# A change to a kernel

A Trainium2 kernel in Tile for eight cores. Each change is traced through the code before it is run; then its result is given, and at the end why.

## The inputs

From the reference program:

~~~python
kernel_name = 'mk_xattn_ffn_d1_seqx_r4_e00080'
~~~

The reference program's inputs, by name, type and shape, before any split over the cores:

~~~text
x: bfloat16 [16, 256, 512]
ctx_2048: bfloat16 [16, 256, 512]
L0_xattn_ssm_kernel: bfloat16 [32, 512]
L0_xattn_D: bfloat16 [32]
L0_ffn_gate_w: bfloat16 [512, 8]
L0_ffn_w_gate: bfloat16 [8, 512, 352]
L0_ffn_w_up: bfloat16 [8, 512, 352]
L0_ffn_w_down: bfloat16 [8, 352, 512]
L0_ffn_sw_gate: bfloat16 [512, 704]
L0_ffn_sw_up: bfloat16 [512, 704]
L0_ffn_sw_down: bfloat16 [704, 512]
~~~

## The kernel

This version passes the check below.

~~~python
import concourse.bass as bass
import concourse.tile as tile
from concourse import mybir
from concourse.libnrt import PhysicalAddress, get_dma_mask_from_physical, logical_to_physical_core_id
from concourse.masks import make_identity
BF = mybir.dt.bfloat16
F32 = mybir.dt.float32
I32 = mybir.dt.int32
U32 = mybir.dt.uint32
ACT = mybir.ActivationFunctionType
OP = mybir.AluOpType
AX = mybir.AxisListType
ET = mybir.EngineType
AXES = ("core_a", "core_b", "hbm")
EPS = 1e-5
def input_shard_spec():
    return {
        "x": (None, AXES, None),
        "ctx_2048": (None, AXES, None),
        "L0_xattn_ssm_kernel": (AXES, None),
        "L0_xattn_D": (AXES,),
    }
def with_ap(ap, dims, extra=0):
    return bass.AP(ap.tensor, ap.offset + extra, [list(ap.ap[0])] + [list(d) for d in dims])
def kernel(tc, ins, outs):
    nc = tc.nc
    x, ctx = ins["x"], ins["ctx_2048"]
    kern, Dv = ins["L0_xattn_ssm_kernel"], ins["L0_xattn_D"]
    gw = ins["L0_ffn_gate_w"]
    wg, wu, wd = ins["L0_ffn_w_gate"], ins["L0_ffn_w_up"], ins["L0_ffn_w_down"]
    sg, su, sd = ins["L0_ffn_sw_gate"], ins["L0_ffn_sw_up"], ins["L0_ffn_sw_down"]
    out = outs[0]
    import contextlib
    with contextlib.ExitStack() as es:
        P = es.enter_context(tc.sbuf_pool(name="persist", bufs=1))
        W = es.enter_context(tc.sbuf_pool(name="weights", bufs=1))
        dram = es.enter_context(tc.tile_pool(name="dram", bufs=1, space=bass.MemoryType.DRAM))
        C = 104
        xt = [P.tile([128, 512], BF, name=f"xt{h}") for h in range(4)]
        ct = [P.tile([128, 512], BF, name=f"ct{h}") for h in range(4)]
        kpad = dram.tile([4, 640], BF, name="kpad")
        zt = P.tile([4, 128], BF, name="zt")
        nc.vector.memset(zt[:], 0.0)
        H = P.tile([128, 4, 512], BF, name="H")
        dcol = P.tile([128, 4], BF, name="dcol")
        def load(eng, dst, src, h):
            eng.dma_start(out=dst[h][:], in_=src[:, h * 8:(h + 1) * 8, :].rearrange("b j l -> j b l"))
        nc.sync.dma_start(out=kpad[:, 128:640], in_=kern[:, :])
        nc.scalar.dma_start(out=kpad[:, 0:128], in_=zt[:])
        k0 = kpad[0:1, 128:640]
        load(nc.sync, ct, ctx, 0)
        load(nc.sync, xt, x, 0)
        load(nc.sync, ct, ctx, 1)
        mhalf = P.tile([128, 1], F32, name="mhalf")
        nc.vector.memset(mhalf[:], -0.5)
        warm = P.tile([128, 1], F32, name="warm")
        nc.scalar.activation(out=warm[:], in_=mhalf[:], func=ACT.Silu)
        nc.scalar.dma_start(out=H[:, 0, :], in_=bass.AP(k0.tensor, k0.offset - 127, [[1, 128], [1, 512]]))
        nc.scalar.dma_start(out=H[:, 1:4, :], in_=bass.AP(k0.tensor, k0.offset + 640 - 127, [[1, 128], [640, 3], [1, 512]]))
        nc.sync.dma_start(out=dcol[:], in_=bass.AP(Dv[:].tensor, Dv[:].offset, [[0, 128], [1, 4]]))
        load(nc.sync, xt, x, 1)
        for h in (2, 3):
            load(nc.sync, ct, ctx, h)
            load(nc.sync, xt, x, h)
        ident = P.tile([128, 128], BF, name="ident")
        make_identity(nc, ident[:])
        anti = P.tile([128, 128], BF, name="anti")
        nc.gpsimd.memset(anti[:], 0.0)
        nc.gpsimd.affine_select(out=anti[:], in_=anti[:], pattern=[[1, 128]], compare_op=OP.not_equal,
                                fill=1.0, base=-127, channel_multiplier=1)
        dcolf = P.tile([128, 4], F32, name="dcolf")
        nc.vector.tensor_copy(dcolf[:], dcol[:])
        dd = P.tile([128, 4, 128], BF, name="dd")
        def mkdd(h):
            nc.vector.tensor_scalar(out=dd[:, h, :], in0=ident[:], scalar1=dcolf[:, h:h + 1], scalar2=None, op0=OP.mult)
        gws = W.tile([128, 4, 8], BF, name="gws")
        nc.sync.dma_start(out=gws[:], in_=gw[:, :].rearrange("(k p) e -> p k e", p=128))
        sgw = W.tile([128, 4, 704], BF, name="sgw")
        suw = W.tile([128, 4, 704], BF, name="suw")
        sdw = W.tile([128, 6, 512], BF, name="sdw")
        nc.sync.dma_start(out=sgw[:], in_=sg[:, :].rearrange("(k p) f -> p k f", p=128))
        nc.sync.dma_start(out=suw[:], in_=su[:, :].rearrange("(k p) f -> p k f", p=128))
        nc.sync.dma_start(out=sdw[:, 0:5, :], in_=sd[0:640, :].rearrange("(k p) f -> p k f", p=128))
        nc.sync.dma_start(out=sdw[64:128, 5, :], in_=sd[640:704, :])
        wgs, wus, wds, wdt = [], [], [], []
        WG = W.tile([128, 8, 4, 352], BF, name="WG")
        WU = W.tile([128, 8, 4, 352], BF, name="WU")
        WD = W.tile([128, 8, 3, 512], BF, name="WD")
        for e in range(8):
            nc.sync.dma_start(out=WG[:, e], in_=wg[e].rearrange("(k p) f -> p k f", p=128))
            nc.sync.dma_start(out=WU[:, e], in_=wu[e].rearrange("(k p) f -> p k f", p=128))
            nc.sync.dma_start(out=WD[:, e, 0:2, :], in_=wd[e][0:256, :].rearrange("(k p) f -> p k f", p=128))
            nc.sync.dma_start(out=WD[32:128, e, 2, :], in_=wd[e][256:352, :])
            wgs.append(WG[:, e]); wus.append(WU[:, e]); wds.append(WD[:, e])
        iotaf = P.tile([128, 256], F32, name="iotaf")
        nc.gpsimd.iota(iotaf[:], pattern=[[1, 256]], base=0, channel_multiplier=0, allow_small_or_imprecise_dtypes=True)
        iota0 = P.tile([128, 256], BF, name="iota0")
        iota1 = P.tile([128, C], BF, name="iota1")
        pcol = P.tile([128, 1], F32, name="pcol")
        nc.gpsimd.iota(pcol[:], pattern=[[0, 1]], base=0, channel_multiplier=1, allow_small_or_imprecise_dtypes=True)
        ones = P.tile([128, 128], BF, name="ones")
        nc.vector.memset(ones[:], 1.0)
        tri = P.tile([128, 128], BF, name="tri")
        nc.gpsimd.affine_select(out=tri[:], in_=ones[:], pattern=[[1, 128]], compare_op=OP.is_gt,
                                fill=0.0, base=0, channel_multiplier=-1)
        io8 = P.tile([128, 2, 8], F32, name="io8")
        nc.gpsimd.iota(io8[:], pattern=[[0, 2], [1, 8]], base=0, channel_multiplier=0, allow_small_or_imprecise_dtypes=True)
        ebase = P.tile([128, 2, 8], F32, name="ebase")
        nc.vector.memset(ebase[:], 2.718281828459045)
        Rm = []
        for g in range(2):
            r = P.tile([128, 2, 8, 4], BF, name=f"Rm{g}")
            for h in range(2):
                nc.vector.memset(r[:, h, :, 1:2], 128.0 * h)
            Rm.append(r)
        stat = P.tile([128, 8, 6], F32, name="stat")
        mv = P.tile([128, 8, 2], F32, name="mv")
        ve = P.tile([128, 8, 1], F32, name="ve")
        rstd = P.tile([128, 8, 1], F32, name="rstd")
        def ln_a(i, src):
            nc.vector.bn_stats(out=stat[:, i, :], in_=src)
            nc.vector.bn_aggr(out=mv[:, i, :], in_=stat[:, i, :])
            nc.vector.tensor_scalar(out=ve[:, i, :], in0=mv[:, i, 1:2], scalar1=EPS, scalar2=None, op0=OP.add)
            nc.gpsimd.tensor_tensor(out=rstd[:, i, :], in0=ve[:, i, :], in1=mhalf[:], op=OP.pow)
        def ln_b(i, src, dst):
            nc.vector.tensor_scalar(out=dst, in0=src, scalar1=mv[:, i, 0:1], scalar2=rstd[:, i, :],
                                    op0=OP.subtract, op1=OP.mult)
        x2 = [P.tile([128, 512], F32, name=f"x2_{h}") for h in range(4)]
        xn = [P.tile([128, 512], BF, name=f"xn{h}") for h in range(4)]
        xnT = [P.tile([128, 4, 256], BF, name=f"xnT{g}") for g in range(2)]
        fin = [P.tile([128, 512], BF, name=f"fin{h}") for h in range(4)]
        comb = [P.tile([128, 2, 8], F32, name=f"comb{g}") for g in range(2)]
        combo = [P.tile([128, 2, 8], F32, name=f"combo{g}") for g in range(2)]
        posm = [P.tile([128, 2, 8], F32, name=f"posm{g}") for g in range(2)]
        flag = P.tile([128, 2], F32, name="flag")
        flagi = P.tile([128, 1], I32, name="flagi")
        ps = es.enter_context(tc.psum_pool(name="ps", bufs=6))
        pacc = es.enter_context(tc.psum_pool(name="pacc", bufs=2))
        F = es.enter_context(tc.sbuf_pool(name="ffn", bufs=2))
        aes = contextlib.ExitStack()
        A = aes.enter_context(tc.sbuf_pool(name="att", bufs=2))
        def lo6(m):
            return 64 if m == 5 else 0
        def lo3(m):
            return 0
        def bank(name="bank"):
            return ps.tile([128, 512], F32, name="bank", tag="bank")
        def bankT():
            return ps.tile([128, 1024], BF, name="bankT", tag="bank")
        G = [P.tile([128, 512], BF, name=f"G{h}") for h in range(4)]
        kTs, qTs, kvs, Ys = {}, {}, {}, {}
        def toep(h):
            gp = bank()
            nc.tensor.matmul(gp[:, 0:128], lhsT=ident[:], rhs=dd[:, h, :], start=True, stop=False)
            nc.tensor.matmul(gp[:, 0:128], lhsT=anti[:], rhs=H[:, h, 0:128], start=False, stop=True)
            nc.tensor.matmul(gp[:, 128:512], lhsT=anti[:], rhs=H[:, h, 128:512], start=True, stop=True)
            nc.scalar.copy(out=G[h][:], in_=gp[:])
        def wrapT(src, dst):
            tp = bankT()[:, 0:512].rearrange("p (l a b) -> p l a b", l=4, a=8)
            for l in range(4):
                nc.tensor.transpose(tp[:, l].rearrange("p a b -> p (a b)"), src[:, l * 128:(l + 1) * 128], ident[:])
            nc.scalar.copy(out=dst[:, :, 0:8, :], in_=tp)
            nc.vector.tensor_copy(dst[:, :, 8:12, :], dst[:, :, 0:4, :])
        qn = {}
        def tk(h):
            kTs[h] = A.tile([128, 4, 12, 16], BF, name="kT", bufs=4)
            wrapT(ct[h][:], kTs[h])
        def qa(h):
            ln_a(h, xt[h][:])
        def qb(h):
            qn[h] = A.tile([128, 512], BF, name="q")
            ln_b(h, xt[h][:], qn[h][:])
        def tq(h):
            qTs[h] = A.tile([128, 4, 12, 16], BF, name="qT", bufs=4)
            wrapT(qn[h][:], qTs[h])
        def kvf(h, parts=1):
            kv = kvs[h] = A.tile([128, 4, 5, 128], BF, name="kv")
            kb = kTs[h][:]
            n = 4 // parts
            for i in range(parts):
                nc.vector.tensor_tensor(
                    out=kv[:, i * n:(i + 1) * n], in0=with_ap(kb, [[192, n], [0, 5], [1, 128]], extra=i * n * 192),
                    in1=with_ap(kb, [[192, n], [16, 5], [1, 128]], extra=i * n * 192), op=OP.mult)
        def conv(h):
            kv = kvs[h]
            Y = Ys[h] = A.tile([128, 4, 5, 128], BF, name="Y")
            B = bank()
            Bv = B[:].rearrange("p (l f) -> p l f", l=4)
            for lt in range(4):
                Aps = bank()
                for mt in range(lt + 1):
                    d = lt - mt
                    lw = G[h][:, d * 128:(d + 1) * 128]
                    nc.tensor.matmul(Aps[:], lhsT=lw, rhs=kv[:, mt, 0:4, :], start=(mt == 0), stop=(mt == lt))
                    nc.tensor.matmul(Bv[:, lt, 0:64], lhsT=lw, rhs=kv[:, mt, 4, 0:64], start=(mt == 0), stop=(mt == lt))
                nc.scalar.copy(out=Y[:, lt, 0:4, :].rearrange("p a b -> p (a b)"), in_=Aps[:])
            nc.scalar.copy(out=Y[:, :, 4, 0:64], in_=Bv[:, :, 0:64])
        Zs, Os = {}, {}
        def zA(h):
            qT, Y = qTs[h], Ys[h]
            Zp = A.tile([128, 4, 5, 128], BF, name="Zp")
            nc.vector.tensor_tensor(out=Zp[:, :, 0:4, :], in0=with_ap(qT[:], [[192, 4], [16, 4], [1, 128]]), in1=Y[:, :, 0:4, :], op=OP.mult)
            nc.vector.tensor_tensor(out=Zp[:, :, 4, :].rearrange("p l (r f) -> p l r f", r=2),
                                    in0=with_ap(qT[:], [[192, 4], [64, 2], [1, 64]], extra=64),
                                    in1=with_ap(Y[:], [[640, 4], [0, 2], [1, 64]], extra=512), op=OP.mult)
            Zs[h] = [Zp, None]
        def zB(h):
            qT, Y = qTs[h], Ys[h]
            Zn = A.tile([128, 4, 3, 8, 16], BF, name="Zn")
            Yv = Y[:].rearrange("p l d (j b) -> p l d j b", b=16)
            for d in (1, 2, 3):
                nc.vector.tensor_tensor(out=Zn[:, :, d - 1, d:8, :], in0=qT[:, :, 0:8 - d, :], in1=Yv[:, :, d, 0:8 - d, :], op=OP.mult)
                nc.vector.tensor_tensor(out=Zn[:, :, d - 1, 0:d, :], in0=qT[:, :, 8 - d:8, :], in1=Yv[:, :, d, 8 - d:8, :], op=OP.mult)
            Zs[h][1] = Zn
        def o(h):
            Zp, Zn = Zs[h]
            O = Os[h] = pacc.tile([128, 512], F32, name="acc") if h < 3 else bank()
            for lt in range(4):
                for e in range(8):
                    lw = Zp[:, lt, e, :] if e < 5 else Zn[:, lt, e - 5].rearrange("p a b -> p (a b)")
                    nc.tensor.matmul(O[:, lt * 128:(lt + 1) * 128], lhsT=lw, rhs=ident[:], start=(e == 0), stop=(e == 7))
        def fx(h):
            nc.vector.tensor_tensor(out=x2[h][:], in0=Os[h][:], in1=xt[h][:], op=OP.add)
            ln_a(4 + h, x2[h][:])
        def xnf(h):
            ln_b(4 + h, x2[h][:], xn[h][:])
        def xT(h):
            tp = bankT()[:, 0:512].rearrange("p (l a) -> p l a", l=4)
            for l in range(4):
                nc.tensor.transpose(tp[:, l], xn[h][:, l * 128:(l + 1) * 128], ident[:])
            nc.scalar.copy(out=xnT[h // 2][:, :, (h % 2) * 128:(h % 2 + 1) * 128], in_=tp)
        idw = {}
        Ss = {}
        R = [dict() for _ in range(2)]
        def logits(g):
            rp = R[g]["rp"] = bank()
            lg = rp[:, 0:16].rearrange("p (h e) -> p h e", h=2)
            for h in range(2):
                for k in range(4):
                    nc.tensor.matmul(lg[:, h, :], lhsT=xnT[g][:, k, h * 128:(h + 1) * 128], rhs=gws[:, k, :], start=(k == 0), stop=(k == 3))
        def rtop(g):
            lg = R[g]["rp"][:, 0:16].rearrange("p (h e) -> p h e", h=2)
            ls = F.tile([128, 2, 8], F32, name="ls")
            nc.vector.tensor_copy(ls[:], lg)
            mx = R[g]["mx"] = F.tile([128, 2, 8], F32, name="mx")
            mi = F.tile([128, 2, 8], U32, name="mi")
            for h in range(2):
                nc.vector.max(out=mx[:, h, :], in_=ls[:, h, :])
            ex = R[g]["ex"] = F.tile([128, 2, 8], F32, name="ex")
            nc.vector.tensor_tensor(out=ex[:], in0=mx[:], in1=mx[:, :, 0:1].to_broadcast([128, 2, 8]), op=OP.subtract)
            nc.gpsimd.tensor_tensor(out=ex[:], in0=ebase[:], in1=ex[:], op=OP.pow)
            for h in range(2):
                nc.vector.max_index(mi[:, h, :], mx[:, h, :], ls[:, h, :])
            mif = F.tile([128, 2, 2], F32, name="mif")
            nc.vector.tensor_copy(mif[:], mi[:, :, 0:2])
            ohs = R[g]["ohs"] = []
            for k in range(2):
                oh = F.tile([128, 2, 8], F32, name=f"oh{k}")
                nc.vector.tensor_tensor(out=oh[:], in0=io8[:], in1=mif[:, :, k:k + 1].to_broadcast([128, 2, 8]), op=OP.is_equal)
                ohs.append(oh)
            M = R[g]["M"] = F.tile([128, 2, 8], BF, name="M")
            nc.vector.tensor_tensor(out=M[:], in0=ohs[0][:], in1=ohs[1][:], op=OP.add)
        def ranks(g):
            rp, M = R[g]["rp"], R[g]["M"]
            rk = rp[:, 32:48].rearrange("p (h e) -> p h e", h=2)
            nc.tensor.matmul(rk[:, 0, :], lhsT=tri[:], rhs=M[:, 0, :], start=True, stop=True)
            nc.tensor.matmul(rk[:, 1, :], lhsT=ones[:], rhs=M[:, 0, :], start=True, stop=False)
            nc.tensor.matmul(rk[:, 1, :], lhsT=tri[:], rhs=M[:, 1, :], start=False, stop=True)
            nc.tensor.matmul(rp[:, 64:72], lhsT=ones[:], rhs=M[:, 0, :], start=True, stop=False)
            nc.tensor.matmul(rp[:, 64:72], lhsT=ones[:], rhs=M[:, 1, :], start=False, stop=True)
            nc.vector.scalar_tensor_tensor(out=posm[g][:], in0=rk, scalar=1.0, in1=M[:], op0=OP.add, op1=OP.mult)
            nc.vector.tensor_reduce(out=flag[:, g:g + 1], in_=rp[:, 64:72], op=OP.max, axis=AX.X)
            Ss[g] = F.tile([128, 2, 8, C], BF, name="S")
        def selS(g, e):
            eng = nc.vector if (g == 0 and e < 2) else nc.gpsimd
            for h in range(2):
                eng.tensor_scalar(out=Ss[g][:, h, e, :], in0=iota1[:], scalar1=posm[g][:, h, e:e + 1], scalar2=None, op0=OP.is_equal)
        def soft(g):
            ex, ohs = R[g]["ex"], R[g]["ohs"]
            sm = F.tile([128, 2, 1], F32, name="sm")
            nc.vector.tensor_reduce(out=sm[:], in_=ex[:], op=OP.add, axis=AX.X)
            nc.vector.reciprocal(sm[:], sm[:])
            wk = F.tile([128, 2, 2], F32, name="wk")
            nc.vector.tensor_tensor(out=wk[:], in0=ex[:, :, 0:2], in1=sm[:].to_broadcast([128, 2, 2]), op=OP.mult)
            t0 = F.tile([128, 2, 8], F32, name="t0")
            nc.vector.tensor_tensor(out=comb[g][:], in0=ohs[0][:], in1=wk[:, :, 0:1].to_broadcast([128, 2, 8]), op=OP.mult)
            nc.vector.tensor_tensor(out=t0[:], in0=ohs[1][:], in1=wk[:, :, 1:2].to_broadcast([128, 2, 8]), op=OP.mult)
            nc.vector.tensor_tensor(out=comb[g][:], in0=comb[g][:], in1=t0[:], op=OP.add)
            c4 = comb[g][:].rearrange("p h (e o) -> p h e o", o=1)
            nc.vector.tensor_copy(Rm[g][:, :, :, 2:3], c4)
            nc.vector.tensor_tensor(out=Rm[g][:, :, :, 3:4], in0=c4, in1=Rm[g][:, :, :, 2:3], op=OP.subtract)
            nc.vector.scalar_tensor_tensor(out=combo[g][:], in0=posm[g][:], scalar=float(C), in1=comb[g][:], op0=OP.is_gt, op1=OP.mult)
        def ids(g):
            ip = bank()
            for e in range(8):
                for h in range(2):
                    nc.tensor.matmul(ip[0:C, e * 4:e * 4 + 4], lhsT=Ss[g][:, h, e, :], rhs=Rm[g][:, h, e, :], start=(h == 0), stop=(h == 1))
            idw[g] = F.tile([128, 8, 2], F32, name="idw")
            nc.vector.tensor_reduce(out=idw[g][0:C], in_=ip[0:C, 0:32].rearrange("p (e a b) -> p e a b", e=8, a=2), op=OP.add, axis=AX.X)
        acc = {}
        shT = {}
        sgs = {}
        def sgp(g, m):
            if m == 0:
                shT[g] = F.tile([128, 6, 256], BF, name="shT", bufs=2)
            o = m * 128 if m < 5 else 576
            p = bank()
            for k in range(4):
                nc.tensor.matmul(p[:, 0:256], lhsT=sgw[:, k, o:o + 128], rhs=xnT[g][:, k, :], start=(k == 0), stop=(k == 3))
            for k in range(4):
                nc.tensor.matmul(p[:, 256:512], lhsT=suw[:, k, o:o + 128], rhs=xnT[g][:, k, :], start=(k == 0), stop=(k == 3))
            sl = F.tile([128, 256], BF, name="sl", bufs=3)
            nc.scalar.activation(out=sl[:], in_=p[:, 0:256], func=ACT.Silu)
            sgs[g, m] = (p, sl)
        def sgm(g, m):
            p, sl = sgs[g, m]
            nc.vector.tensor_tensor(out=shT[g][:, m, :], in0=p[:, 256:512], in1=sl[:], op=OP.mult)
        def sd_(g, ts):
            for t in ts:
                a = acc[g, t] = pacc.tile([128, 512], F32, name="acc")
                for m in range(6):
                    nc.tensor.matmul(a[:], lhsT=shT[g][lo6(m):, m, t * 128:(t + 1) * 128], rhs=sdw[lo6(m):, m, :], start=(m == 0), stop=False)
        xgT, hTs, ys, STs = {}, {}, {}, {}
        def disp(g, e):
            p = bank()
            pv = p[:, 0:4 * C].rearrange("p (k c) -> p k c", k=4)
            for k in range(4):
                for h in range(2):
                    nc.tensor.matmul(pv[:, k, :], lhsT=xn[2 * g + h][:, k * 128:(k + 1) * 128], rhs=Ss[g][:, h, e, :], start=(h == 0), stop=(h == 1))
            xg = xgT[g, e] = F.tile([128, 4, C], BF, name="xg", bufs=3)
            nc.vector.tensor_copy(xg[:], pv)
        def selT(g, e):
            ST = STs[g, e] = F.tile([128, 256], BF, name="ST", bufs=3)
            nc.vector.tensor_scalar(out=ST[0:C], in0=iota0[0:C], scalar1=idw[g][0:C, e, 0:1], scalar2=None, op0=OP.is_equal)
        def gateup(g, e):
            pg, pu = bank(), bank()
            for (p, w) in ((pg, wgs[e]), (pu, wus[e])):
                for m in range(3):
                    o = m * 128 if m < 2 else 224
                    for k in range(4):
                        nc.tensor.matmul(p[:, m * C:(m + 1) * C], lhsT=w[:, k, o:o + 128], rhs=xgT[g, e][:, k, :], start=(k == 0), stop=(k == 3))
            sl = F.tile([128, 3 * C], BF, name="slr")
            nc.scalar.activation(out=sl[:], in_=pg[:, 0:3 * C], func=ACT.Silu)
            hT = hTs[g, e] = F.tile([128, 3, C], BF, name="hTr", bufs=3)
            nc.vector.tensor_tensor(out=hT[:].rearrange("p m c -> p (m c)"), in0=pu[:, 0:3 * C], in1=sl[:], op=OP.mult)
        def down(g, e):
            p = bank()
            for m in range(3):
                nc.tensor.matmul(p[0:C, :], lhsT=hTs[g, e][:, m, :], rhs=wds[e][:, m, :], start=(m == 0), stop=(m == 2))
            y = ys[g, e] = F.tile([128, 512], BF, name="y", bufs=3)
            nc.scalar.activation(out=y[0:C], in_=p[0:C, :], func=ACT.Copy, scale=idw[g][0:C, e, 1:2])
        def combine(g, e):
            for t in range(2):
                nc.tensor.matmul(acc[g, t][:], lhsT=STs[g, e][0:C, t * 128:(t + 1) * 128], rhs=ys[g, e][0:C, :], start=False, stop=(e == 7))
        def final(g):
            for t in range(2):
                h = 2 * g + t
                nc.vector.tensor_tensor(out=fin[h][:], in0=acc[g, t][:], in1=x2[h][:], op=OP.add)
        def consts():
            nc.vector.tensor_copy(iota0[:], iotaf[:])
            nc.vector.tensor_scalar(out=iota1[:], in0=iotaf[:, 0:C], scalar1=1.0, scalar2=None, op0=OP.add)
            for g in range(2):
                nc.vector.tensor_copy(Rm[g][:, :, :, 0:1].rearrange("p a b c -> p (a b c)"), pcol[:].to_broadcast([128, 16]))
        def step(g, i, extra=None):
            if i + 2 < 8: disp(g, i + 2)
            if i + 1 < 8: gateup(g, i + 1)
            if i + 1 < 8: selT(g, i + 1)
            if extra: extra()
            if i < 8: down(g, i)
            if i >= 1: combine(g, i - 1)
        mg = tc.manual_schedule(engines={ET.PE, ET.DVE, ET.Activation, ET.Pool})
        mg.__enter__()
        mkdd(0)
        tk(0); kvf(0, 2); toep(0); mkdd(1); tk(1); qa(0); toep(1); kvf(1); qb(0); qa(1); qb(1)
        conv(0); tq(0); tk(2); mkdd(2); mkdd(3)
        conv(1); tq(1); tk(3); toep(2); zA(0); zB(0); kvf(2); o(0)
        conv(2); toep(3); consts(); zA(1); zB(1); fx(0); kvf(3); o(1); xnf(0); xT(0)
        conv(3); fx(1); qa(2); xnf(1); qb(2); xT(1); logits(0); qa(3)
        for c in range(4):
            nc.gpsimd.memset(WD[0:32, 2 * c:2 * c + 2, 2, :], 0.0)
        sgp(0, 0); tq(2); rtop(0); qb(3); sgp(0, 1); sgm(0, 0); zA(2); sgp(0, 2); sgm(0, 1); tq(3); ranks(0); zB(2)
        sgp(0, 3); sgm(0, 2); selS(0, 0); sgp(0, 4); sgm(0, 3); selS(0, 1); o(2); sgp(0, 5); sgm(0, 4); fx(2)
        disp(0, 0); sgm(0, 5); soft(0)
        disp(0, 1)
        for e in range(2, 8):
            selS(0, e)
        sd_(0, [0]); ids(0); xnf(2); gateup(0, 0); selT(0, 0); sd_(0, [1]); xT(2)
        def e4():
            logits(1); rtop(1)
        def e5():
            ranks(1)
            nc.vector.tensor_tensor(out=flag[:, 0:1], in0=flag[:, 0:1], in1=flag[:, 1:2], op=OP.max)
            nc.vector.tensor_scalar(out=flagi[:], in0=flag[:, 0:1], scalar1=float(C) + 0.5, scalar2=None, op0=OP.is_gt)
            selS(1, 0); selS(1, 1)
            soft(1)
        extras = [lambda: zA(3), lambda: zB(3), lambda: (o(3), fx(3)), lambda: (xnf(3), xT(3)), e4, e5,
                  lambda: [selS(1, e) for e in range(2, 8)]]
        for i in range(7):
            step(0, i, extras[i])
        aes.close()
        RP = es.enter_context(tc.sbuf_pool(name="recvp", bufs=1))
        recv = [RP.tile([128, 8, 512], BF, name=f"recv{h}") for h in range(4)]
        for h in range(4):
            nc.gpsimd.memset(recv[h][:], 0.0)
        rv = nc.values_load(flagi[0:1, 0:1], min_val=0, max_val=1)
        sgp(1, 0); down(0, 7); sgm(1, 0); combine(0, 6); sgp(1, 1); sgm(1, 1); disp(1, 0); combine(0, 7); sgp(1, 2); sgm(1, 2); ids(1); disp(1, 1)
        with tc.If(rv > 0):
            with tc.For_i(0, 8) as e:
                for g in range(2):
                    hT = F.tile([128, 3, 256], BF, name="ohT")
                    for m in range(3):
                        o = m * 128 if m < 2 else 224
                        p = bank()
                        for (w, q0) in ((WG, 0), (WU, 256)):
                            for k in range(4):
                                nc.tensor.matmul(p[:, q0:q0 + 256], lhsT=w[:, bass.ds(e, 1), k, o:o + 128].rearrange("p a f -> p (a f)"),
                                                 rhs=xnT[g][:, k, :], start=(k == 0), stop=(k == 3))
                        sl = F.tile([128, 256], BF, name="sl", bufs=3)
                        nc.scalar.activation(out=sl[:], in_=p[:, 0:256], func=ACT.Silu)
                        nc.vector.tensor_tensor(out=hT[:, m, :], in0=p[:, 256:512], in1=sl[:], op=OP.mult)
                    for t in range(2):
                        p = bank()
                        for m in range(3):
                            nc.tensor.matmul(p[:], lhsT=hT[:, m, t * 128:(t + 1) * 128],
                                             rhs=WD[:, bass.ds(e, 1), m, :].rearrange("p a f -> p (a f)"), start=(m == 0), stop=(m == 2))
                        x2t = x2[2 * g + t]
                        nc.vector.scalar_tensor_tensor(out=x2t[:], in0=p[:], scalar=combo[g][:, t, bass.ds(e, 1)], in1=x2t[:], op0=OP.mult, op1=OP.add)
        mg.__exit__(None, None, None)
        ov = out[:, :, :].rearrange("b (c h j) l -> c h j b l", c=8, h=4)
        def store(h):
            nc.sync.dma_start(out=ov[0, h], in_=fin[h][:])
            for c in range(1, 8):
                (nc.gpsimd if h >= 2 and c >= 6 else nc.sync).dma_start(out=ov[c, h], in_=recv[h][:, c, :])
        def exchange(cc, hs):
            for arm in tc.SwitchCoreId([ET.Pool]):
                rank = arm.logical % 8
                if rank == 0:
                    cc.wait_entry_barrier(synchronizes=[])
                    tot = sum(bin(get_dma_mask_from_physical(
                        logical_to_physical_core_id(arm.logical - rank + c, arm.node_id_4), arm.pa.phys)).count("1") for c in range(1, 8))
                    for h in hs:
                        cc.wait_inc(cc.sems[h], tot, acquire=[recv[h][:]])
                else:
                    dphys = logical_to_physical_core_id(arm.logical - rank, arm.node_id_4)
                    dpa = PhysicalAddress.from_phys(dphys)
                    mask = get_dma_mask_from_physical(arm.pa.phys, dphys)
                    for h in hs:
                        cc.remote_dma(recv[h][:, rank, :], fin[h][:], remote_sem=cc.sems[h],
                                      pid=dpa.pnc, routing_id=dpa.rid, dma_engine_mask=mask)
        eng = {ET.PE, ET.DVE, ET.Activation, ET.Pool}
        with tc.collective(replica_groups=[list(range(8))], shared_outs=[r[:] for r in recv], sems=4) as cc:
            with tc.manual_schedule(engines=eng):
                sgp(1, 3); final(0); sgp(1, 4); sgm(1, 3); sgp(1, 5); sgm(1, 4); gateup(1, 0); sgm(1, 5); selT(1, 0); sd_(1, [0, 1])
            exchange(cc, [0, 1])
            with tc.manual_schedule(engines=eng):
                for i in range(7):
                    step(1, i)
                    if i == 0:
                        store(0); store(1)
                down(1, 7); combine(1, 6); combine(1, 7); final(1)
            exchange(cc, [2, 3])
            store(2); store(3)
~~~

## The check

Each version is built for the chip and then run in the instruction-level simulator with its race detector on. The run must end, and the outputs must be finite and agree with the reference within bounds. A version can fail by a data race, a semaphore race, a deadlock, NaN or inf, wrong values, a read of memory that it has not written, or a refusal by the build. The simulator fills memory that was never written with NaN and refuses most reads of bytes that still belong to an earlier tile. Tile gives a tile its slot at its first write; tiles of one tag take their slots in the order in which the code first writes them, while other ready work may be reordered; a deadlock over slots is found when the kernel is built. The race detector takes semaphore waits and drains, with what follows from them, as order. Queue order serves between TensorE's matmuls and transposes, except in the row-tile case below; on another engine it does not order a compute instruction's write after an earlier compute instruction's read, whatever the distance. It also counts as data races, when nothing orders them, two engines on one PSUM bank and 32-partition quadrant, reads included; two matmuls from different row tiles of one tiling mode into one bank and quadrant; and two Pool instructions in which different Q7 cores both read or both write the same 16 partitions, the cores being counted from each operand's start partition. A wait on an engine's compute instruction covers its earlier compute instructions. Most reads of SBUF or PSUM bytes last written under another tensor's name are refused, padding included.

## Change 1, to the kernel above

~~~diff
--- before.py
+++ after.py
@@ -117,6 +117,7 @@
         mv = P.tile([128, 8, 2], F32, name="mv")
         ve = P.tile([128, 8, 1], F32, name="ve")
         rstd = P.tile([128, 8, 1], F32, name="rstd")
+        nmr = P.tile([128, 8, 1], F32, name="nmr")
         def ln_a(i, src):
             nc.vector.bn_stats(out=stat[:, i, :], in_=src)
             nc.vector.bn_aggr(out=mv[:, i, :], in_=stat[:, i, :])
@@ -160,6 +161,7 @@
             for l in range(4):
                 nc.tensor.transpose(tp[:, l].rearrange("p a b -> p (a b)"), src[:, l * 128:(l + 1) * 128], ident[:])
             nc.scalar.copy(out=dst[:, :, 0:8, :], in_=tp)
+        def wr(dst):
             nc.vector.tensor_copy(dst[:, :, 8:12, :], dst[:, :, 0:4, :])
         qn = {}
         def tk(h):
@@ -174,19 +176,22 @@
             qTs[h] = A.tile([128, 4, 12, 16], BF, name="qT", bufs=4)
             wrapT(qn[h][:], qTs[h])
         def kvf(h, parts=1):
-            kv = kvs[h] = A.tile([128, 4, 5, 128], BF, name="kv")
+            kv = kvs[h] = A.tile([128, 4, 5, 128], BF, name="kv", bufs=3)
             kb = kTs[h][:]
             n = 4 // parts
             for i in range(parts):
                 nc.vector.tensor_tensor(
                     out=kv[:, i * n:(i + 1) * n], in0=with_ap(kb, [[192, n], [0, 5], [1, 128]], extra=i * n * 192),
                     in1=with_ap(kb, [[192, n], [16, 5], [1, 128]], extra=i * n * 192), op=OP.mult)
-        def conv(h):
+        Bs = {}
+        def conv(h, lts):
             kv = kvs[h]
-            Y = Ys[h] = A.tile([128, 4, 5, 128], BF, name="Y")
-            B = bank()
-            Bv = B[:].rearrange("p (l f) -> p l f", l=4)
-            for lt in range(4):
+            if lts[0] == 0:
+                Ys[h] = A.tile([128, 4, 5, 128], BF, name="Y")
+                Bs[h] = bank()
+            Y = Ys[h]
+            Bv = Bs[h][:].rearrange("p (l f) -> p l f", l=4)
+            for lt in lts:
                 Aps = bank()
                 for mt in range(lt + 1):
                     d = lt - mt
@@ -194,7 +199,8 @@
                     nc.tensor.matmul(Aps[:], lhsT=lw, rhs=kv[:, mt, 0:4, :], start=(mt == 0), stop=(mt == lt))
                     nc.tensor.matmul(Bv[:, lt, 0:64], lhsT=lw, rhs=kv[:, mt, 4, 0:64], start=(mt == 0), stop=(mt == lt))
                 nc.scalar.copy(out=Y[:, lt, 0:4, :].rearrange("p a b -> p (a b)"), in_=Aps[:])
-            nc.scalar.copy(out=Y[:, :, 4, 0:64], in_=Bv[:, :, 0:64])
+            if lts[-1] == 3:
+                nc.scalar.copy(out=Y[:, :, 4, 0:64], in_=Bv[:, :, 0:64])
         Zs, Os = {}, {}
         def zA(h):
             qT, Y = qTs[h], Ys[h]
@@ -222,8 +228,11 @@
         def fx(h):
             nc.vector.tensor_tensor(out=x2[h][:], in0=Os[h][:], in1=xt[h][:], op=OP.add)
             ln_a(4 + h, x2[h][:])
+            i = 4 + h
+            nc.gpsimd.scalar_tensor_tensor(out=nmr[:, i, :], in0=mv[:, i, 0:1], scalar=-1.0, in1=rstd[:, i, :], op0=OP.mult, op1=OP.mult)
         def xnf(h):
-            ln_b(4 + h, x2[h][:], xn[h][:])
+            i = 4 + h
+            nc.scalar.activation(out=xn[h][:], in_=x2[h][:], func=ACT.Identity, scale=rstd[:, i, :], bias=nmr[:, i, :])
         def xT(h):
             tp = bankT()[:, 0:512].rearrange("p (l a) -> p l a", l=4)
             for l in range(4):
@@ -272,7 +281,7 @@
             nc.vector.tensor_reduce(out=flag[:, g:g + 1], in_=rp[:, 64:72], op=OP.max, axis=AX.X)
             Ss[g] = F.tile([128, 2, 8, C], BF, name="S")
         def selS(g, e):
-            eng = nc.vector if (g == 0 and e < 2) else nc.gpsimd
+            eng = nc.vector if (g == 0 and e < 4) else nc.gpsimd
             for h in range(2):
                 eng.tensor_scalar(out=Ss[g][:, h, e, :], in0=iota1[:], scalar1=posm[g][:, h, e:e + 1], scalar2=None, op0=OP.is_equal)
         def soft(g):
@@ -290,13 +299,15 @@
             nc.vector.tensor_copy(Rm[g][:, :, :, 2:3], c4)
             nc.vector.tensor_tensor(out=Rm[g][:, :, :, 3:4], in0=c4, in1=Rm[g][:, :, :, 2:3], op=OP.subtract)
             nc.vector.scalar_tensor_tensor(out=combo[g][:], in0=posm[g][:], scalar=float(C), in1=comb[g][:], op0=OP.is_gt, op1=OP.mult)
-        def ids(g):
+        def ids(g, es_=(0, 8)):
+            lo, hi = es_
             ip = bank()
-            for e in range(8):
+            for e in range(lo, hi):
                 for h in range(2):
                     nc.tensor.matmul(ip[0:C, e * 4:e * 4 + 4], lhsT=Ss[g][:, h, e, :], rhs=Rm[g][:, h, e, :], start=(h == 0), stop=(h == 1))
-            idw[g] = F.tile([128, 8, 2], F32, name="idw")
-            nc.vector.tensor_reduce(out=idw[g][0:C], in_=ip[0:C, 0:32].rearrange("p (e a b) -> p e a b", e=8, a=2), op=OP.add, axis=AX.X)
+            if lo == 0:
+                idw[g] = F.tile([128, 8, 2], F32, name="idw")
+            nc.vector.tensor_reduce(out=idw[g][0:C, lo:hi, :], in_=ip[0:C, lo * 4:hi * 4].rearrange("p (e a b) -> p e a b", e=hi - lo, a=2), op=OP.add, axis=AX.X)
         acc = {}
         shT = {}
         sgs = {}
@@ -328,9 +339,12 @@
                 for h in range(2):
                     nc.tensor.matmul(pv[:, k, :], lhsT=xn[2 * g + h][:, k * 128:(k + 1) * 128], rhs=Ss[g][:, h, e, :], start=(h == 0), stop=(h == 1))
             xg = xgT[g, e] = F.tile([128, 4, C], BF, name="xg", bufs=3)
-            nc.vector.tensor_copy(xg[:], pv)
+            if g == 0 and e >= 2:
+                nc.scalar.copy(out=xg[:], in_=pv)
+            else:
+                nc.vector.tensor_copy(xg[:], pv)
         def selT(g, e):
-            ST = STs[g, e] = F.tile([128, 256], BF, name="ST", bufs=3)
+            ST = STs[g, e] = F.tile([128, 256], BF, name=f"ST{g}", bufs=(3 if g == 0 else 8))
             nc.vector.tensor_scalar(out=ST[0:C], in0=iota0[0:C], scalar1=idw[g][0:C, e, 0:1], scalar2=None, op0=OP.is_equal)
         def gateup(g, e):
             pg, pu = bank(), bank()
@@ -347,13 +361,13 @@
             p = bank()
             for m in range(3):
                 nc.tensor.matmul(p[0:C, :], lhsT=hTs[g, e][:, m, :], rhs=wds[e][:, m, :], start=(m == 0), stop=(m == 2))
-            y = ys[g, e] = F.tile([128, 512], BF, name="y", bufs=3)
+            y = ys[g, e] = F.tile([128, 512], BF, name=f"y{g}", bufs=(3 if g == 0 else 8))
             nc.scalar.activation(out=y[0:C], in_=p[0:C, :], func=ACT.Copy, scale=idw[g][0:C, e, 1:2])
-        def combine(g, e):
-            for t in range(2):
+        def combine(g, e, ts=(0, 1)):
+            for t in ts:
                 nc.tensor.matmul(acc[g, t][:], lhsT=STs[g, e][0:C, t * 128:(t + 1) * 128], rhs=ys[g, e][0:C, :], start=False, stop=(e == 7))
-        def final(g):
-            for t in range(2):
+        def final(g, ts=(0, 1)):
+            for t in ts:
                 h = 2 * g + t
                 nc.vector.tensor_tensor(out=fin[h][:], in0=acc[g, t][:], in1=x2[h][:], op=OP.add)
         def consts():
@@ -367,43 +381,42 @@
             if i + 1 < 8: selT(g, i + 1)
             if extra: extra()
             if i < 8: down(g, i)
-            if i >= 1: combine(g, i - 1)
+            if i >= 1: combine(g, i - 1, (0, 1) if g == 0 else (0,))
         mg = tc.manual_schedule(engines={ET.PE, ET.DVE, ET.Activation, ET.Pool})
         mg.__enter__()
         mkdd(0)
-        tk(0); kvf(0, 2); toep(0); mkdd(1); tk(1); qa(0); toep(1); kvf(1); qb(0); qa(1); qb(1)
-        conv(0); tq(0); tk(2); mkdd(2); mkdd(3)
-        conv(1); tq(1); tk(3); toep(2); zA(0); zB(0); kvf(2); o(0)
-        conv(2); toep(3); consts(); zA(1); zB(1); fx(0); kvf(3); o(1); xnf(0); xT(0)
-        conv(3); fx(1); qa(2); xnf(1); qb(2); xT(1); logits(0); qa(3)
+        tk(0); wr(kTs[0]); kvf(0, 2); toep(0); mkdd(1); tk(1); wr(kTs[1]); qa(0); toep(1); kvf(1); mkdd(2); mkdd(3); qb(0); qa(1)
         for c in range(4):
             nc.gpsimd.memset(WD[0:32, 2 * c:2 * c + 2, 2, :], 0.0)
-        sgp(0, 0); tq(2); rtop(0); qb(3); sgp(0, 1); sgm(0, 0); zA(2); sgp(0, 2); sgm(0, 1); tq(3); ranks(0); zB(2)
-        sgp(0, 3); sgm(0, 2); selS(0, 0); sgp(0, 4); sgm(0, 3); selS(0, 1); o(2); sgp(0, 5); sgm(0, 4); fx(2)
-        disp(0, 0); sgm(0, 5); soft(0)
-        disp(0, 1)
-        for e in range(2, 8):
-            selS(0, e)
-        sd_(0, [0]); ids(0); xnf(2); gateup(0, 0); selT(0, 0); sd_(0, [1]); xT(2)
-        def e4():
-            logits(1); rtop(1)
-        def e5():
+        conv(0, [0, 1]); tk(2); qb(1); wr(kTs[2]); conv(0, [2]); tq(0); kvf(2); conv(0, [3]); wr(qTs[0]); tq(1); qa(2)
+        conv(1, [0, 1]); zA(0); zB(0); toep(2); tk(3); conv(1, [2, 3]); wr(qTs[1]); wr(kTs[3]); toep(3); kvf(3); o(0)
+        conv(2, [0, 1, 2, 3]); qb(2); zA(1); zB(1); fx(0); tq(2); wr(qTs[2]); o(1); qa(3); xnf(0); xT(0)
+        conv(3, [0, 1, 2, 3]); consts(); qb(3); fx(1); xnf(1); tq(3); wr(qTs[3]); zA(2); xT(1); logits(0)
+        sgp(0, 0); zB(2); rtop(0); sgp(0, 1); sgm(0, 0); ranks(0); sgm(0, 1); o(2)
+        zA(3); sgp(0, 2); selS(0, 0); selS(0, 1); sgp(0, 3); sgm(0, 2); zB(3); sgp(0, 4); sgm(0, 3); fx(2); disp(0, 0); selS(0, 4); selS(0, 5); sgm(0, 4)
+        sgp(0, 5); o(3); soft(0); selS(0, 2); selS(0, 3); sgm(0, 5); xnf(2)
+        disp(0, 1); fx(3); selS(0, 6); selS(0, 7); sd_(0, [0]); gateup(0, 0); xT(2); ids(0, (0, 4)); selT(0, 0); xnf(3); sd_(0, [1]); xT(3)
+        def e0():
+            logits(1); rtop(1); ids(0, (4, 8))
+        def e1():
             ranks(1)
             nc.vector.tensor_tensor(out=flag[:, 0:1], in0=flag[:, 0:1], in1=flag[:, 1:2], op=OP.max)
             nc.vector.tensor_scalar(out=flagi[:], in0=flag[:, 0:1], scalar1=float(C) + 0.5, scalar2=None, op0=OP.is_gt)
-            selS(1, 0); selS(1, 1)
-            soft(1)
-        extras = [lambda: zA(3), lambda: zB(3), lambda: (o(3), fx(3)), lambda: (xnf(3), xT(3)), e4, e5,
-                  lambda: [selS(1, e) for e in range(2, 8)]]
+            for e in range(8):
+                selS(1, e)
+        extras = {0: e0, 1: e1, 2: lambda: soft(1), 6: lambda: ids(1)}
         for i in range(7):
-            step(0, i, extras[i])
-        aes.close()
-        RP = es.enter_context(tc.sbuf_pool(name="recvp", bufs=1))
-        recv = [RP.tile([128, 8, 512], BF, name=f"recv{h}") for h in range(4)]
-        for h in range(4):
-            nc.gpsimd.memset(recv[h][:], 0.0)
+            step(0, i, extras.get(i))
+            if i == 2:
+                aes.close()
+                RP = es.enter_context(tc.sbuf_pool(name="recvp", bufs=1))
+                recv = [RP.tile([128, 8, 512], BF, name=f"recv{h}") for h in range(4)]
+                nc.gpsimd.memset(recv[0][:], 0.0)
+                nc.gpsimd.memset(recv[1][:], 0.0)
+            if i in (3, 4):
+                nc.vector.memset(recv[i - 1][:], 0.0)
         rv = nc.values_load(flagi[0:1, 0:1], min_val=0, max_val=1)
-        sgp(1, 0); down(0, 7); sgm(1, 0); combine(0, 6); sgp(1, 1); sgm(1, 1); disp(1, 0); combine(0, 7); sgp(1, 2); sgm(1, 2); ids(1); disp(1, 1)
+        sgp(1, 0); down(0, 7); sgm(1, 0); combine(0, 6); sgp(1, 1); sgm(1, 1); disp(1, 0); combine(0, 7); sgp(1, 2); sgm(1, 2); disp(1, 1)
         with tc.If(rv > 0):
             with tc.For_i(0, 8) as e:
                 for g in range(2):
@@ -457,6 +470,12 @@
                     step(1, i)
                     if i == 0:
                         store(0); store(1)
-                down(1, 7); combine(1, 6); combine(1, 7); final(1)
+                down(1, 7); combine(1, 6, (0,))
+                for e in range(4):
+                    combine(1, e, (1,))
+                combine(1, 7, (0,)); final(1, (0,))
+                for e in range(4, 8):
+                    combine(1, e, (1,))
+                final(1, (1,))
             exchange(cc, [2, 3])
             store(2); store(3)
~~~

### Trace

1. Hunks in order.
   - `nmr` is a new P tile [128,8,1].
   - `wrapT` loses its DVE wrap copy, which becomes `wr(dst)`.
   - `kv` goes to bufs=3.
   - `conv` takes `lts`; `Bs[h]` holds its PSUM bank across calls.
   - `fx` gains a Pool `scalar_tensor_tensor`; `xnf` moves to ScalarE.
   - `selS(0, e)` uses VectorE for e<4.
   - `ids` is split by expert range.
   - `disp` with g=0, e>=2 is evacuated by ScalarE.
   - Tags `ST`, `y` become `ST0`/`ST1`, `y0`/`y1` (3 and 8 slots).
   - `combine`, `final` take `ts`.
   - The schedule is reordered, A closes after step 2, recv[2:4] are cleared on DVE, and t=1 combines of g=1 come last.

2. Wrapped columns: can a reader meet unwritten columns 8:12? `kvf` reads offsets to 64+127=191, so it needs them. The order has `wr(kTs[0]); kvf(0, 2)`, `wr(kTs[1])` before `kvf(1)`, `wr(kTs[2])` before `kvf(2)`, `wr(kTs[3])` before `kvf(3)`. `zA` reads qT to 175: `wr(qTs[0])` precedes `zA(0)`, `wr(qTs[1])` stands before `zA(1)`, `wr(qTs[2])` before `zA(2)`, `wr(qTs[3])` before `zA(3)`. `zB` reads only 0:8. Every wrap has a writer.

3. Attention slots. `q` has two: `qb(2)` needs `tq(0)`, `qb(3)` needs `tq(1)`, both earlier. `kv` has three: `kvf(3)` needs conv(0), finished two lines before. `Y` has two: conv(2) needs `zA(0); zB(0)`, conv(3) needs `zA(1); zB(1)`, earlier. `Zp`/`Zn` have two: `zA(2)` follows `o(0)`, and `zA(3)`, `zB(3)` follow `o(1)`. No cycle here.

4. PSUM ring of six, taken pessimistically as round robin. In conv(0) first writes are Aps0, B0, Aps1, tk2, Aps2, tq0, Aps3, tq1. After B0 come five (Aps1, tk2, Aps2, tq0, Aps3) before tq1 would want B0's bank; by then conv(0,[3]) has issued all B0 matmuls and the ScalarE copy. conv(1): Aps0, B1, Aps1, toep2, tk3, Aps2, Aps3 puts Aps3 sixth of the line, still the fifth after B1. B0's per-`lt` groups occupy separate columns and run one after another, so no `start` clears an open sum. Even the pessimistic ring runs through.

5. Held `rp` banks. For g=1, `logits(1)` writes in step 0; then `ids(0,(4,8))`, `down(0,0)`, `disp(0,3)` and two of `gateup(0,2)` make five, and `ranks(1)` comes before `down(0,1)`. For g=0 only sgp(0,0), sgp(0,1) intervene. `o(3)` takes a bank, read by `fx(3)` after `disp(0,1)`, one bank later. Held sgp banks never exceed two. The two acc slots: `o(2)` follows `fx(0)`, `sd_(0,[0])` follows `fx(1)`, `sd_(0,[1])` follows `fx(2)`. These close.

6. New operands. The Pool instruction reads mv and rstd and writes nmr, all SBUF, starting at partition 0, one column each. `rstd` comes from the Pool pow before it; each core rereads its own partitions and Tile supplies waits. Whether Pool takes this opcode is not stated by the Trainium skill; no printed line forbids it. ScalarE computes func(scale*in+bias) with [P,1] pointers: rstd*x + (-mean*rstd) is the old normalisation. Identity is fp32 internally and the rounding to bf16 is as before.

7. `ids(0,(0,4))` needs selS 0..3 and soft(0)'s Rm; both precede. It allocates idw and writes 0:4. selT(0,0), selT(0,1), down(0,0) read entries 0, 1. `ids(0,(4,8))` fills 4:8 in step 0, and selT(0,4) is in step 3. `ids(1)` in step 6 follows soft(1) in step 2 and all selS(1,e) in step 1. idw[1] takes a second slot.

8. Deferred combines: acc[1,1] receives sd_ m=0..5, then e=0..3, then e=4..7 with stop at 7; `final(1,(1,))` follows. Eight `ST1`/`y1` slots keep all eight experts, so no slot wait points back at a later combine. acc[1,0] gets e=0..6 in steps and tail, then 7.

9. A closes after step 2; its last reader is o(3), before step 0. recv clears come after the close and are ordered against the earlier owners by Tile. All four recv tiles are still cleared before the collective. WD's memset rows 0:32 are disjoint from the DMA rows 32:128 and still precede down.

10. Space in bytes per partition. P: 7×4096 + x2 8192 + small tiles 5408 = 42272. W: 64+11264+6144+45056+24576 = 87104. F: 41280, of which ST1 4096, y1 8192, ohT 3072. A: 6144+2048+6144+15360+10240+10240+6144 = 56320. All tags at once: 226976, against 224 KiB = 229376 and against about 208 KiB. A static reservation of the whole F pool under 208 KiB would be refused by about 13984.

11. Does that sum ever live at once? Tiles get slots at first write. ST1, y1 and ohT are first written after A has closed. With A live the sum is 226976 − 15360 = 211616, below about 208 KiB by about 1,200; afterwards 42272+87104+41280+32768 = 203424. Giving g=1 its own tags makes the eight-slot groups start after A's bytes are free. Whether the pool reserves all tags up front lies in unseen builder lines; this stays the main risk.

12. Weighing: order, slots, banks and values close on printed lines. The riskiest new access is the first write of y1/ST1, closed only if `aes.close()` frees space before it; a refusal for space would otherwise come first, with the Pool opcode a smaller risk. The forecast is a pass.

Verdict before the run: it passes the check (chance of passing: 66 in 100).

### Result

The version was refused by the build.

~~~text
ValueError: I-508: Engine Pool is invalid for TensorScalarPtr instruction. Must be DVE. A scalar_tensor_tensor runs only on the Vector engine (DVE), and the compiler refuses the program. Use nc.vector.scalar_tensor_tensor
~~~

## Trying a fix

I-508 says that engine Pool is invalid for `TensorScalarPtr` and that a `scalar_tensor_tensor` runs only on the Vector engine. The one such call on `nc.gpsimd` is the line that the change adds to `fx`, which writes `nmr[:, i, :]`; the other `scalar_tensor_tensor` calls, in `ranks`, `soft` and the overflow loop, are on `nc.vector`. Step 6 named this opcode only as an open risk. The refusal concerns the engine, not operands or order. The repair can supply minus mean times `rstd` from an engine that takes the instruction, before `xnf` reads it as the bias. Issuing the same call on `nc.vector` keeps one fused instruction, its operands and the ScalarE normalisation. Splitting it into two Pool instructions would also do, but is larger.

~~~diff
--- before.py
+++ after.py
@@ -230,5 +230,5 @@
             ln_a(4 + h, x2[h][:])
             i = 4 + h
-            nc.gpsimd.scalar_tensor_tensor(out=nmr[:, i, :], in0=mv[:, i, 0:1], scalar=-1.0, in1=rstd[:, i, :], op0=OP.mult, op1=OP.mult)
+            nc.vector.scalar_tensor_tensor(out=nmr[:, i, :], in0=mv[:, i, 0:1], scalar=-1.0, in1=rstd[:, i, :], op0=OP.mult, op1=OP.mult)
         def xnf(h):
             i = 4 + h
~~~

The patched call is on the named engine, and all operands are SBUF columns from partition 0. VectorE now waits for the Pool `pow`, which needs only `ve`, `mhalf` and earlier Pool work, so no cycle forms. No tile or slot is added. The refusal may have hidden a space fault: the trace's 226976 bytes for all tags together exceed about 208 KiB, while its live peak of 211616 fits. The VectorE clears of `recv` are a smaller risk. A pass is more likely. Chance of passing: 66 in 100.

The patched version was refused by the build.

~~~text
ValueError: Not enough space for pool "att" with 55 kb per partition, max_allocated=0 in MemoryType.SB. There was 41.1875 kb per partition left
Pool allocated at kernel.py:142
~~~

### A second try, on top of the first

The first fault is gone: I-508 no longer appears, and the space fault that it hid now shows. Pool `att` needs 55 kb, the 56320 bytes of step 10, and 41.1875 kb, or 42176 bytes, were left, so 14144 are missing. The whole of `F` is thus reserved before `A`, against step 11. The change set this off with the eight-slot tags `ST1` and `y1` in `F` and a third `kv` slot in `A`. The repair has to take at least 14144 bytes out of `F` while `A` is open. `ST1` (4096), `y1` (8192) and `ohT` (3072) make 15360 and are first used after `aes.close()`. A pool opened there holds them, and every slot count stays. Moving the two enlarged tags alone gives only 12288.

~~~diff
--- before.py
+++ after.py
@@ -345,5 +345,5 @@
                 nc.vector.tensor_copy(xg[:], pv)
         def selT(g, e):
-            ST = STs[g, e] = F.tile([128, 256], BF, name=f"ST{g}", bufs=(3 if g == 0 else 8))
+            ST = STs[g, e] = (F if g == 0 else F2).tile([128, 256], BF, name=f"ST{g}", bufs=(3 if g == 0 else 8))
             nc.vector.tensor_scalar(out=ST[0:C], in0=iota0[0:C], scalar1=idw[g][0:C, e, 0:1], scalar2=None, op0=OP.is_equal)
         def gateup(g, e):
@@ -362,5 +362,5 @@
             for m in range(3):
                 nc.tensor.matmul(p[0:C, :], lhsT=hTs[g, e][:, m, :], rhs=wds[e][:, m, :], start=(m == 0), stop=(m == 2))
-            y = ys[g, e] = F.tile([128, 512], BF, name=f"y{g}", bufs=(3 if g == 0 else 8))
+            y = ys[g, e] = (F if g == 0 else F2).tile([128, 512], BF, name=f"y{g}", bufs=(3 if g == 0 else 8))
             nc.scalar.activation(out=y[0:C], in_=p[0:C, :], func=ACT.Copy, scale=idw[g][0:C, e, 1:2])
         def combine(g, e, ts=(0, 1)):
@@ -410,4 +410,5 @@
             if i == 2:
                 aes.close()
+                F2 = es.enter_context(tc.sbuf_pool(name="late", bufs=2))
                 RP = es.enter_context(tc.sbuf_pool(name="recvp", bufs=1))
                 recv = [RP.tile([128, 8, 512], BF, name=f"recv{h}") for h in range(4)]
@@ -421,5 +422,5 @@
             with tc.For_i(0, 8) as e:
                 for g in range(2):
-                    hT = F.tile([128, 3, 256], BF, name="ohT")
+                    hT = F2.tile([128, 3, 256], BF, name="ohT")
                     for m in range(3):
                         o = m * 128 if m < 2 else 224
~~~

With 15360 bytes out of `F`, 57536 remain for the 56320 of `att`, a margin of 1216. After its close the late pool and `recvp` take 15360 + 32768 = 48128 of the same 57536. `selT(1, 0)`, `down(1, 0)` and the overflow loop all come after step 2 of group 0, so `F2` exists by then. Slot order is unchanged. The remaining risk is a race or a slot fault that the refusals hid. Chance of passing: 80 in 100.

The patched version passed the check.

The run shows no further fault that the check can see; it was not run on a chip. The 14144 bytes did not all have to come out of `F`, as the second try says: any pool open together with `att`, or `att` itself, could have given up part of them. The late pool cures the space fault with every slot count kept. No printed run shows what further order it adds. The first patch moves the `nmr` work from Pool to VectorE, which gives up that part of the offload. The `recvp` pool could also have held `ST1`, `y1` and `ohT`, with `bufs=2` on `ohT`.

## Why change 1 failed

Two rules decide the case. The first comes from the build's message: the instruction form may be issued on VectorE alone, whatever its operands. Before the change no line put it on Pool.

The second is borne out by the next message and the passing run: a pool takes the space of all its tags when it opens, so a tag first written after another pool's close still counts while that pool is open. Slots are given at first write, but only inside space already reserved.

What protected the first kernel was room. Without the new eight-slot groups `F` was 12288 bytes smaller, without `nmr` the pool `P` was 32 smaller, and `A` needed 51200. That left 54496 for 51200, a margin of 3296. The change adds 12288 + 32 + 5120 = 17440, which passes the margin by the missing 14144. The eight-slot groups alone, or the third `kv` slot alone, would already have passed it.

On a chip. The build refuses this version, so no program exists and nothing reaches a chip.

The trace in hindsight. Step 6 went wrong. It raised the right suspicion and closed it with "no printed line forbids it", as if an unlisted restriction did not exist. The printed code gave a warning: each passing `scalar_tensor_tensor` is on `nc.vector`, so the opcode had no precedent on Pool.

Step 11 went wrong too. It took slot assignment at first write for the reservation of the pool, so its peak of 211616 was not the figure that counts. Step 10 had the deciding comparison: its static sum exceeds 208 KiB by 13984. The message gives 160 bytes more, which the printed lines do not explain. Step 12 rightly ranked space as a risk, but called the opcode the smaller one and expected the space refusal first. The opcode refusal came first, and the forecast of a pass was wrong.

Three small counts are off. In step 2, `zA` reads qT to offset 191, not 175: its second instruction reaches 64+64+63, which the wrapped columns still cover. In step 3, conv(0) finishes on the line just before `kvf(3)`, not two lines before. In step 4, Aps3 of conv(1) is seventh of the listed first writes, not sixth; it is the fifth after B1, as stated. None alters a conclusion.

To carry over. When a change adds an instruction on Pool, check that the opcode itself is allowed there, and count a kernel that uses it only on `nc.vector` as a warning; here `scalar_tensor_tensor` is DVE-only. When it adds slots or tags, sum every tag of each pool open at the same time, also those first written later, and put late tags into a pool opened after the earlier one closes.
